# Low half of the second block's split of the transposed second norm moved from VectorE to TensorE and ScalarE

A Trainium2 kernel in raw Bass, reviewed for correctness before it was run.

## The reference

~~~python
import numpy as np
import jax
import jax.numpy as jnp
def _softmax(x, axis=-1):
    return jax.nn.softmax(x, axis=axis)
def _gelu(x):
    return jax.nn.gelu(x, approximate=True)
def _silu(x):
    return jax.nn.silu(x)
def _sigmoid(x):
    return jax.nn.sigmoid(x)
def _layernorm(x, axis=-1, eps=1e-05):
    m = jnp.mean(x, axis=axis, keepdims=True)
    v = jnp.var(x, axis=axis, keepdims=True)
    return (x - m) / jnp.sqrt(v + eps)
def _scatter_add(tgt, idx, src, axis=0):
    return tgt.at[idx].add(src)
def _segment_sum(src, seg, n):
    return jax.ops.segment_sum(src, seg, n)
kernel_name = 'mk_seq_preln_d1_jaxref_r8_60cff7'
def setup_inputs(seed: int=0):
    np.random.seed(seed)
    _w = jnp.asarray
    def _L0_attn_setup():
        import jax, jax.numpy as jnp
        import numpy as np
        D_MODEL, D_STATE, BATCH, SEQ_LEN = (128, 64, 4, 512)
        key = jax.random.key(seed)
        k1, k2, k3, k4 = jax.random.split(key, 4)
        x = jax.random.normal(k1, (BATCH, SEQ_LEN, D_MODEL), dtype=jnp.float32)
        A = jax.random.normal(k2, (D_STATE, D_STATE), dtype=jnp.float32) * 0.01
        B = jax.random.normal(k3, (D_STATE, D_MODEL), dtype=jnp.float32) * 0.01
        C = jax.random.normal(k4, (D_MODEL, D_STATE), dtype=jnp.float32) * 0.01
        D = jnp.ones((D_MODEL,), dtype=jnp.float32)
        return {'x': x, 'A': A, 'B': B, 'C': C, 'D': D}
    _L0_attn_in = _L0_attn_setup()
    def _L0_ffn_setup():
        import jax, jax.numpy as jnp
        import numpy as np
        B, S, H, F, E = (1, 256, 128, 256, 8)
        def _swiglu(x, wg, wu, wd):
            return jax.nn.silu(x @ wg.T) * (x @ wu.T) @ wd.T
        key = jax.random.key(seed)
        ks = jax.random.split(key, 8)
        sc = 1.0 / np.sqrt(H)
        scf = 1.0 / np.sqrt(F)
        return {'hidden_states': jax.random.normal(ks[0], (B, S, H), jnp.float32), 'gate_w': jax.random.normal(ks[1], (E, H), jnp.float32) * sc, 'shared_gate': jax.random.normal(ks[2], (F, H), jnp.float32) * sc, 'shared_up': jax.random.normal(ks[3], (F, H), jnp.float32) * sc, 'shared_down': jax.random.normal(ks[4], (H, F), jnp.float32) * scf, 'r_gate': jax.random.normal(ks[5], (E, F, H), jnp.float32) * sc, 'r_up': jax.random.normal(ks[6], (E, F, H), jnp.float32) * sc, 'r_down': jax.random.normal(ks[7], (E, H, F), jnp.float32) * scf}
    _L0_ffn_in = _L0_ffn_setup()
    _d = {'L0_attn_x': _L0_attn_in['x'], 'L0_attn_A': _L0_attn_in['A'], 'L0_attn_B': _L0_attn_in['B'], 'L0_attn_C': _L0_attn_in['C'], 'L0_attn_D': _L0_attn_in['D'], 'L0_ffn_gate_w': _L0_ffn_in['gate_w'], 'L0_ffn_shared_gate': _L0_ffn_in['shared_gate'], 'L0_ffn_shared_up': _L0_ffn_in['shared_up'], 'L0_ffn_shared_down': _L0_ffn_in['shared_down'], 'L0_ffn_r_gate': _L0_ffn_in['r_gate'], 'L0_ffn_r_up': _L0_ffn_in['r_up'], 'L0_ffn_r_down': _L0_ffn_in['r_down']}
    _x0 = _d['L0_attn_x']
    _d['L0_attn_x'] = jax.random.normal(jax.random.fold_in(jax.random.key(seed), 1), (16, 512, 128), dtype=_x0.dtype)
    del _x0
    return _d
def reference(L0_attn_x, L0_attn_A, L0_attn_B, L0_attn_C, L0_attn_D, L0_ffn_gate_w, L0_ffn_shared_gate, L0_ffn_shared_up, L0_ffn_shared_down, L0_ffn_r_gate, L0_ffn_r_up, L0_ffn_r_down):
    def _L0_attn_ref(x, A, B, C, D):
        import jax, jax.numpy as jnp
        import numpy as np
        D_MODEL, D_STATE, BATCH, SEQ_LEN = (128, 64, 4, 512)
        a = jnp.diagonal(A)
        Bu = jnp.einsum('sd,bld->lbs', B, x)
        def step(h, bu_t):
            h = a * h + bu_t
            return (h, h)
        h0 = jnp.zeros((x.shape[0], a.shape[0]), dtype=x.dtype)
        _, hs = jax.lax.scan(step, h0, Bu)
        y = jnp.einsum('ds,lbs->bld', C, hs) + D * x
        return y
    def _L0_ffn_ref(hidden_states, gate_w, shared_gate, shared_up, shared_down, r_gate, r_up, r_down):
        import jax, jax.numpy as jnp
        import numpy as np
        B, S, H, F, E = (1, 256, 128, 256, 8)
        def _swiglu(x, wg, wu, wd):
            return jax.nn.silu(x @ wg.T) * (x @ wu.T) @ wd.T
        b, s, h = hidden_states.shape
        x = hidden_states.reshape(-1, h)
        shared_out = _swiglu(x, shared_gate, shared_up, shared_down)
        logits = x @ gate_w.T
        top_id = jnp.argmax(logits, axis=-1)
        score = jax.nn.sigmoid(jnp.max(logits, axis=-1))
        xs = x * score[:, None]
        def body(acc, ws):
            wg, wu, wd, e = ws
            xe = jnp.where((top_id == e)[:, None], xs, 0.0)
            return (acc + _swiglu(xe, wg, wu, wd), None)
        acc0 = jnp.zeros_like(x)
        routed_out, _ = jax.lax.scan(body, acc0, (r_gate, r_up, r_down, jnp.arange(E)))
        return (shared_out + routed_out).reshape(b, s, h)
    x = L0_attn_x
    x = x + _L0_attn_ref(_layernorm(x, axis=-1), L0_attn_A, L0_attn_B, L0_attn_C, L0_attn_D)
    x = x + _L0_ffn_ref(_layernorm(x, axis=-1), L0_ffn_gate_w, L0_ffn_shared_gate, L0_ffn_shared_up, L0_ffn_shared_down, L0_ffn_r_gate, L0_ffn_r_up, L0_ffn_r_down)
    return x
_drawn_inputs = setup_inputs
def setup_inputs(seed=0):
    import zlib
    import numpy as np
    out = dict(_drawn_inputs(seed))
    spreads = {'L0_attn_D': (1.0, 0.2)}
    factors = {'L0_attn_A': 35.827, 'L0_attn_B': 4.788, 'L0_attn_C': 4.686}
    for name, (base, spread) in spreads.items():
        noise = np.random.default_rng([zlib.crc32(name.encode()), seed]).standard_normal(out[name].shape)
        drawn = base * np.exp(spread * noise) if base else spread * noise
        out[name] = jnp.asarray(drawn.astype(out[name].dtype))
    for name, factor in factors.items():
        out[name] = (out[name] * factor).astype(out[name].dtype)
    return out
~~~

## The kernel before

This version passed the check below.

Parts that the change does not touch are left out, as marked.

~~~python
from contextlib import ExitStack
import numpy as np
import concourse.bass as bass
from concourse import mybir
P = 128
F32 = mybir.dt.float32
F16 = mybir.dt.float16
I32 = mybir.dt.int32
ALU = mybir.AluOpType
ACT = mybir.ActivationFunctionType
AX = mybir.AxisListType.X
SH = 2
SLOTS = P * SH
ROW = 264
PITCH = 66
REGION = PITCH * P
BIG_EXPONENT = 0x7F800000
LN_EPS = 1e-5
X_SCALE = 256.0
W_SCALE = 1024.0
XRING = 12
IN_WEIGHTS = 8
XTRING = 4
ROUTE = 5
START = 3
LATE = 8
MIDDLE = 5
GROUP = 2
# ... lines 29 to 34 left out
def const_layout(E, GT, TILES):
    return columns((("identity", P), ("b_w", P // 2), ("c_w", P), ("a_col", 1), ("d_col", 1), ("router", E),
                    ("numbers", E), ("segment", E * (GT + 1)), ("region", E), ("ones_e", E),
                    ("round_up", E), ("tile_no", TILES)))
def after(engine, semaphore, count):
    if count > 0:
        engine.wait_ge(semaphore, count)
def block_kernel(nc, x, weights, consts, tri_ones, token_ids, pads, out):
    BATCH, SEQ, D = x.shape
    N = D // 2
    F = 2 * D
    EW = weights.shape[2] // F
    E = EW - 1
    FC = F // P
    T = BATCH * SEQ
    NT = T // P
    BT = SEQ // P
    PT = 2 * BT
    PAIRS = BATCH // 2
    BLOCKS = BATCH
    EARLY = BLOCKS - LATE
    FIRST = EARLY + MIDDLE
    WHOLE = NT // SH
    TILES = WHOLE + E - 1
    assert D == P and FC == 2 and SEQ == 512 and REGION % SLOTS == 0
    GT = GROUP * PT
    GROUPS = PAIRS // GROUP
    LAST = PAIRS - 1
# ... lines 63 to 69 left out
    table = nc.dram_tensor("table", (E * REGION + E * SLOTS, ROW), F32, kind="Internal").ap()
    with ExitStack() as ctx:
        def sb(name, shape, dtype=F32):
            return ctx.enter_context(nc.sbuf_tensor(name, shape, dtype))
        def sem(name):
            return ctx.enter_context(nc.semaphore(name))
# ... lines 76 to 79 left out
        row_top = rows[:, :, 2 * D + 1]
        n2T_hi = sb("n2T_hi", [P, T], F16)
        n2T_lo = sb("n2T_lo", [P, T], F16)
        w_split = sb("w_split", [P, 2, 2, EW, F], F16)
        w_full = sb("w_full", [P, 3, EW * F])
        w_line = w_full[:].rearrange("p k f -> p (k f)")
        const = sb("const", [P, CW])
        tri = sb("tri", [P, P], F16)
        ones = sb("ones", [P, P], F16)
        ids = sb("ids", [P, NT], I32)
        router_split = sb("router_split", [P, 2, E], F16)
        eps1 = sb("eps1", [P, 1])
        eps2 = sb("eps2", [P, 1])
        warm = sb("warm", [P, 1])
        ones_f = sb("ones_f", [3, P])
        d_diag = sb("d_diag", [P, P])
        w_max = sb("w_max", [P, 3])
        w_two = sb("w_two", [3, 1])
        w_diag = sb("w_diag", [3, 3])
        w_mul = sb("w_mul", [P, 3])
        l_scale = sb("l_scale", [P, 1])
        g_scale = sb("g_scale", [P, 1])
        h_scale = sb("h_scale", [P, 1])
        half = sb("half", [P, 1])
        stats1 = sb("stats1", [P, PT, 6])
        sums1 = [sb(f"sums1_{k}", [P, PT, 3]) for k in range(2)]
        gap1 = sb("gap1", [P, PT])
        gap_sq1 = sb("gap_sq1", [P, PT])
        var1 = [sb(f"var1_{k}", [P, PT]) for k in range(2)]
        sd1 = [sb(f"sd1_{k}", [P, PT]) for k in range(2)]
        r1 = [sb(f"r1_{k}", [P, PT]) for k in range(2)]
        nb1 = [sb(f"nb1_{k}", [P, PT]) for k in range(2)]
        n1 = sb("n1", [P, PT, D])
        n1T = [sb(f"n1T{b}", [P, SEQ]) for b in range(2)]
        h = sb("h", [P, SEQ])
        stats2 = sb("stats2", [P, PT, 6])
        sums2 = [sb(f"sums2_{k}", [P, PT, 3]) for k in range(2)]
# ... lines 117 to 123 left out
        first_top = sb("first_top", [P, GT])
        one_hot = [sb(f"one_hot{k}", [P, E, GT + 1], F16) for k in range(2)]
        before = [sb(f"before{k}", [P, E, GT + 1], F16) for k in range(2)]
        picked = sb("picked", [P, GT, E])
        tanh = sb("tanh", [P, XRING, SH])
# ... lines 129 to 149 left out
        silu = [n1T[0][:], n1T[1][:]]
        hid = [sb(f"hid{k}", [P, SEQ]) for k in range(4)]
        x_rings = (w_line[:, 0:IN_WEIGHTS * SH * ROW].rearrange("p (k s r) -> p k s r", k=IN_WEIGHTS, s=SH),
                   sb("x_ring", [P, XRING - IN_WEIGHTS, SH, ROW])[:])
        x_in = [x_rings[k // IN_WEIGHTS][:, k % IN_WEIGHTS] for k in range(XRING)]
        xT_hi = [sb(f"xT_hi{k}", [P, SLOTS], F16) for k in range(XTRING)]
        xT_lo = [sb(f"xT_lo{k}", [P, SLOTS], F16) for k in range(XTRING)]
        bank = [ctx.enter_context(nc.psum_tensor(f"bank{k}", [P, 512], F32)) for k in range(8)]
        identity = const[:, col["identity"]]
        b_w = const[:, col["b_w"]]
        c_w = const[:, col["c_w"]]
# ... lines 161 to 169 left out
        scratch = sb("scratch", [P, KEPT])
        gate_bank, up_bank, down_bank, tile_bank = (bank[0:2], bank[2:4], bank[4:6], bank[6:8])
        logit_bank = bank[7][:, bank7["logits"]]
        rank_bank = bank[7][:, bank7["ranks"]].rearrange("p (t e) -> p t e", t=GT)
        top_bank = bank[7][0:3, bank7["logits"]]
        two_bank = bank[7][:, bank7["two"]]
        count_bank = bank[7][:, 0:E]
        numbers = scratch[:, None, kept["numbers"]].to_broadcast([P, GT, E])
        segment = scratch[:, kept["segment"]]
        inverse = scratch[:, kept["inverse"]]
        w_top = scratch[0:3, kept["top"]]
        s_const, s_tri, s_ids = sem("consts_loaded"), sem("tri_loaded"), sem("ids_loaded")
        s_x = [sem(f"x_loaded{q}") for q in range(PAIRS)]
        s_w = [sem(f"weights_loaded{k}") for k in range(3)]
        s_eps, s_ones = sem("eps_set"), sem("ones_set")
        s_rowset, s_idset, s_dummy = sem("rows_cleared"), sem("row_ids_set"), sem("dummy_rows_stored")
        s_padded = sem("pads_stored")
        s_parked = sem("psum_constants_set")
        s_rhi, s_rlo = sem("router_hi_ready"), sem("router_lo_ready")
        s_wmax, s_wtop, s_wtwo = sem("weight_max_ready"), sem("weight_max_transposed"), sem("weight_powers_ready")
        s_diag, s_scale = sem("weight_diag_steps"), sem("scale_steps")
        s_whi, s_wlo = sem("weights_hi"), sem("weights_lo")
        s_bn1, s_agg1, s_var1, s_sd1 = sem("stats1_done"), sem("aggregate1_steps"), sem("var1_ready"), sem("sd1_ready")
        s_r1, s_nb1 = sem("r1_steps"), sem("nb1_ready")
        s_n1, s_t1, s_n1T, s_bu = sem("n1_ready"), sem("n1_transposed"), sem("n1T_ready"), sem("bu_ready")
        s_h, s_y, s_x1 = sem("h_ready"), sem("y_ready"), sem("x1_ready")
        s_ddiag = sem("d_diag_ready")
        s_bn2, s_agg2, s_var2, s_sd2 = sem("stats2_done"), sem("aggregate2_steps"), sem("var2_ready"), sem("sd2_ready")
        s_r2, s_nb2, s_n2 = sem("r2_steps"), sem("nb2_ready"), sem("n2_ready")
        s_t2, s_hi, s_lo = sem("n2_transposed"), sem("n2T_hi_ready"), sem("n2T_lo_ready")
        s_logit, s_route = sem("logits_ready"), sem("route_steps")
        s_carry, s_before = sem("carry_ready"), sem("before_ready")
        s_rank, s_picked, s_place = sem("ranks_ready"), sem("picked_ready"), sem("place_ready")
        s_tanh, s_score, s_scaled = sem("tile_tanh_ready"), sem("tile_score_ready"), sem("tile_scaled")
        s_scattered = [sem(f"rows_scattered{k}") for k in range(4)]
        s_first_rows = [sem(f"late_rows_scattered{k}") for k in range(4)]
        s_count, s_map = sem("expert_counts_ready"), sem("tile_map_steps")
        s_g, s_u, s_silu, s_hid = sem("sh_gate"), sem("sh_up"), sem("sh_silu"), sem("sh_hidden")
        s_o, s_base = sem("sh_down"), sem("sh_base")
        s_late = sem("sh_late_ready")
        s_out = sem("output_stored")
        s_xin = [sem(f"tile_loaded{k}") for k in range(XRING)]
        s_xt, s_xh, s_xl = sem("tile_transposed"), sem("tile_hi"), sem("tile_lo")
        r_g, r_u, r_silu, r_hid = sem("ro_gate"), sem("ro_up"), sem("ro_silu"), sem("ro_hidden")
        r_o, r_out = sem("ro_down"), sem("result_ready")
        s_stored = [sem(f"result_stored{k}") for k in range(XRING)]
        MAP = 24
        def block_of(b):
            return (b + LATE) % BLOCKS
        x_tiles = x.rearrange("b (t p) d -> p (b t) d", p=P)
# ... lines 220 to 222 left out
        def _(sp):
            def load_x(q):
                sp.dma_start(x1[:, PT * q:PT * (q + 1), :], x_tiles[:, PT * q:PT * (q + 1), :]).then_inc(s_x[q], 16)
            load_x(0)
            sp.dma_start(const[:], consts).then_inc(s_const, 16)
            load_x(1)
            sp.dma_start(w_full[:, 0, :], weights[0]).then_inc(s_w[0], 16)
# ... lines 230 to 239 left out
            def load_tile(j):
                k = j % XRING
                n = halves(j)
                after(sp, s_stored[k], stored(k, j))
                nc.sync.reg_load(row_reg[j % 2], tile_rows[0:1, j:j + 1])
                row = nc.sync.snap(row_reg[j % 2], min_val=0, max_val=E * (REGION + SLOTS) - P * n)
# ... lines 246 to 265 left out
        def _(pe):
            mm = nc.tensor.matmul
            def transpose_n1(q):
                for b in range(2):
                    pe.wait_ge(s_n1, q * 2 + b + 1)
                    after(pe, s_n1T, q * 2 + b - 1)
                    for t in range(BT):
                        last = nc.tensor.transpose(bank[b][:, P * t:P * (t + 1)], n1[:, BT * b + t, :], identity)
                    last.then_inc(s_t1, 1)
            def bu(q):
                after(pe, s_h, q)
                for b in range(2):
                    pe.wait_ge(s_n1T, q * 2 + b + 1)
                    last = mm(bank[2][N * b:N * (b + 1), :], b_w, n1T[b][:], start=True, stop=True)
                last.then_inc(s_bu, 1)
            def skip(q):
                if q == 0:
                    pe.wait_ge(s_ddiag, 1)
                after(pe, s_x1, q * 2)
                for b in range(2):
                    for t in range(BT):
                        mm(bank[3 + b][:, P * t:P * (t + 1)], n1T[b][:, P * t:P * (t + 1)], d_diag[:],
                           start=(t == 0), stop=False)
            def y(q):
                pe.wait_ge(s_h, q + 1)
                for t in range(BT):
                    for b in range(2):
                        last = mm(bank[3 + b][:, P * t:P * (t + 1)], h[N * b:N * (b + 1), P * t:P * (t + 1)],
                                  c_w[N * b:N * (b + 1), :], start=False, stop=(t == BT - 1))
                last.then_inc(s_y, 1)
            def transpose_n2(q, b):
                pe.wait_ge(s_n2, q * 2 + b + 1)
                after(pe, s_lo, q * 2 + b - 1)
                for t in range(BT):
                    i = q * PT + BT * b + t
                    last = nc.tensor.transpose(bank[5 + b][:, P * t:P * (t + 1)], n2[:, i, :], identity)
                last.then_inc(s_t2, 1)
            def logits(g):
                if g == 0:
                    pe.wait_ge(s_rlo, 1)
                    pe.wait_ge(s_parked, 2)
                pe.wait_ge(s_lo, (g + 1) * GROUP * 2)
                after(pe, s_before, g)
                for t in range(GT):
                    i = g * GT + t
                    tok = slice(i * P, (i + 1) * P)
                    o = logit_bank[:, E * t:E * (t + 1)]
                    mm(o, n2T_hi[:, tok], router_split[:, 0, :], start=True, stop=False)
                    mm(o, n2T_hi[:, tok], router_split[:, 1, :], start=False, stop=False)
                    last = mm(o, n2T_lo[:, tok], router_split[:, 0, :], start=False, stop=True)
                last.then_inc(s_logit, 1)
            def ranks(g):
                if g == 0:
                    pe.wait_ge(s_tri, 32)
                pe.wait_ge(s_before, g + 1)
                after(pe, s_picked, g)
                mm(rank_bank, tri[:], one_hot[g % 2][:, :, 1:GT + 1].rearrange("p e t -> p t e"), start=True, stop=False)
                mm(rank_bank, ones[:], before[g % 2][:, :, 0:GT].rearrange("p e t -> p t e"),
                   start=False, stop=True).then_inc(s_rank, 1)
            def counts():
                pe.wait_ge(s_picked, GROUPS)
                mm(count_bank, ones[:], before[(GROUPS - 1) % 2][:, :, GT], start=True, stop=True).then_inc(s_count, 1)
            def weight_top():
                pe.wait_ge(s_wmax, 3)
                nc.tensor.transpose(top_bank, w_max[:], identity).then_inc(s_wtop, 1)
            def weight_two():
                pe.wait_ge(s_ones, 1)
                pe.wait_ge(s_diag, 4)
                mm(two_bank, ones_f[:], w_diag[:], start=True, stop=True).then_inc(s_wtwo, 1)
            def shared_gate_up(b):
                tok = slice(block_of(b) * SEQ, (block_of(b) + 1) * SEQ)
                pe.wait_ge(s_lo, block_of(b) + 1)
                for c in range(FC):
                    f = slice(P * c, P * (c + 1))
                    for kind, banks, used, done in ((0, gate_bank, s_silu, s_g), (1, up_bank, s_hid, s_u)):
                        after(pe, used, b * FC + (c - FC + 1))
                        if b == 0 and c == 1 and kind == 1:
                            pe.wait_ge(s_x1, LAST * 2 + 1)
                        o = banks[c][:]
                        mm(o, w_split[:, 0, kind, 0, f], n2T_hi[:, tok], start=True, stop=False)
                        mm(o, w_split[:, 0, kind, 0, f], n2T_lo[:, tok], start=False, stop=False)
                        mm(o, w_split[:, 1, kind, 0, f], n2T_hi[:, tok], start=False, stop=True).then_inc(done, 1)
            def shared_down(b):
                par = b % 2
                pe.wait_ge(s_hid, b * FC + FC)
                after(pe, s_base, min(b - 1, EARLY))
                after(pe, s_late, b - 1 - EARLY)
                for t in range(BT):
                    tok = slice(P * t, P * (t + 1))
                    o = down_bank[par][:, tok]
                    for c in range(FC):
                        f = slice(P * c, P * (c + 1))
                        last = mm(o, hid[2 * par + c][:, tok], w_full[:, 2, f], start=(c == 0), stop=(c == FC - 1))
                last.then_inc(s_o, 1)
            def transpose_tile(j):
                pe.wait_ge(s_scaled, j + 1)
                after(pe, s_xl, j - 1)
                for s in range(halves(j)):
                    last = nc.tensor.transpose(tile_bank[j % 2][:, P * s:P * (s + 1)], x_in[j % XRING][:, s, D:2 * D], identity)
                last.then_inc(s_xt, 1)
            w_flat = w_split[:].rearrange("p h k e f -> p (h k e f)")
# ... lines 367 to 375 left out
            def routed_gate_up(j):
# ... lines 377 to 380 left out
                for kind, banks, used, done in ((0, gate_bank, r_silu, r_g), (1, up_bank, r_hid, r_u)):
                    after(pe, used, j - 1)
                    for c in range(FC):
                        o = banks[j % 2][:, w * c:w * (c + 1)]
                        mm(o, w_of(kind, e, 0, c), xT_hi[k][:, 0:w], start=True, stop=False)
                        mm(o, w_of(kind, e, 0, c), xT_lo[k][:, 0:w], start=False, stop=False)
                        last = mm(o, w_of(kind, e, 1, c), xT_hi[k][:, 0:w], start=False, stop=True)
                    last.then_inc(done, 1)
            def routed_down(j):
                pe.wait_ge(r_hid, j + 1)
                after(pe, r_out, j - 1)
                for s in range(halves(j)):
                    o = down_bank[j % 2][:, P * s:P * (s + 1)]
                    for c in range(FC):
                        slot = slice(width(j) * c + P * s, width(j) * c + P * (s + 1))
                        last = mm(o, hid[j % 4][:, slot], down_of(j, c), start=(c == 0), stop=(c == FC - 1))
                last.then_inc(r_o, 1)
            pe.wait_ge(s_const, 16)
            for s in range(-1, PAIRS):
                if s >= 1:
                    transpose_n2(s - 1, 0)
                if s >= 0:
                    y(s)
                if s >= 1:
                    transpose_n2(s - 1, 1)
                if s == 1:
                    weight_two()
                if s < LAST:
                    transpose_n1(s + 1)
                    bu(s + 1)
                    skip(s + 1)
                if s == 0:
                    weight_top()
                if s >= 2 and s % GROUP == 0:
                    logits(s // GROUP - 1)
                if 3 <= s < LAST and s % GROUP == 1:
                    ranks(s // GROUP - 1)
            pe.wait_ge(s_wlo, 2)
            pe.wait_ge(s_n1T, PAIRS * 2)
            pe.wait_ge(s_h, PAIRS)
            for b in range(FIRST):
                shared_gate_up(b)
                if b == 1:
                    pe.wait_ge(s_w[2], 16)
                    pe.wait_ge(s_x1, PAIRS * 2)
                if b == 4:
                    logits(GROUPS - 1)
                if b == 5:
                    ranks(GROUPS - 1)
                if b >= 1:
                    shared_down(b - 1)
                if b == 1:
                    ranks(GROUPS - 2)
                if b == 3:
                    pe.wait_ge(s_base, 2)
                    transpose_n2(LAST, 0)
                    transpose_n2(LAST, 1)
                if b == 6:
                    counts()
# ... lines 440 to 474 left out
        def _(act):
            run = nc.scalar.activation
            def std1(q):
                act.wait_ge(s_var1, q + 1)
                after(act, s_r1, q - 1)
                run(sd1[q % 2][:], var1[q % 2][:], ACT.Sqrt, bias=eps1[:, 0:1], scale=1.0 / D).then_inc(s_sd1, 1)
            def std2(q):
                act.wait_ge(s_var2, q + 1)
                after(act, s_r2, q - 1)
                run(sd2[q % 2][:], var2[q % 2][:], ACT.Sqrt, bias=eps2[:, 0:1],
                    scale=X_SCALE ** -2 / D).then_inc(s_sd2, 1)
            def norm1(q):
                act.wait_ge(s_nb1, q + 1)
                after(act, s_t1, q * 2)
                for t in range(PT):
                    last = run(n1[:, t, :], x1[:, q * PT + t, :], ACT.Identity, bias=nb1[q % 2][:, t:t + 1],
                               scale=r1[q % 2][:, t:t + 1])
                    if t % BT == BT - 1:
                        last.then_inc(s_n1, 1)
            def copy_n1T(q, b):
                act.wait_ge(s_t1, q * 2 + b + 1)
                after(act, s_y, q)
                run(n1T[b][:], bank[b][:], ACT.Copy).then_inc(s_n1T, 1)
            def norm2(q, b):
                act.wait_ge(s_nb2, q + 1)
                for t in range(BT * b, BT * (b + 1)):
                    i = q * PT + t
                    last = run(n2[:, i, :], x1[:, i, :], ACT.Identity, bias=nb2[q % 2][:, t:t + 1],
                               scale=r2[q % 2][:, t:t + 1])
                last.then_inc(s_n2, 1)
            def split_hi(q, b):
                act.wait_ge(s_t2, q * 2 + b + 1)
                tok = slice((q * 2 + b) * SEQ, (q * 2 + b + 1) * SEQ)
                run(n2T_hi[:, tok], bank[5 + b][:], ACT.Copy).then_inc(s_hi, 1)
            def router_hi():
                act.wait_ge(s_scale, 2)
                run(router_split[:, 0, :], router_f, ACT.Copy, scale=w_mul[:, 0:1]).then_inc(s_rhi, 1)
            def shared_weights_hi(k):
                act.wait_ge(s_scale, 2)
                run(w_split[:, 0, k, 0, :], w_full[:, k, 0:F], ACT.Copy, scale=w_mul[:, 1 + k:2 + k]).then_inc(s_whi, 1)
            def routed_weights_hi(k):
                run(w_split[:, 0, k, 1:EW, :], w_full[:, k, F:].rearrange("p (e f) -> p e f", e=E), ACT.Copy,
                    scale=w_mul[:, 1 + k:2 + k]).then_inc(s_whi, 1)
            def shared_silu(s, c):
                act.wait_ge(s_g, s + 1)
                after(act, s_hid, s - 1)
                run(silu[c], gate_bank[c][:], ACT.Silu, scale=g_scale[:, 0:1]).then_inc(s_silu, 1)
            def late_base(b):
                n = block_of(b)
                act.wait_ge(s_o, b + 1)
                if b == EARLY:
                    for k in range(4):
                        act.wait_ge(s_first_rows[k], 16 * LATE * BT // 4)
                run(x1[:, n * BT:(n + 1) * BT, :], down_bank[b % 2][:].rearrange("p (t d) -> p t d", t=BT),
                    ACT.Copy).then_inc(s_late, 1)
            act.wait_ge(s_eps, 3)
            run(warm[:], eps1[:], ACT.Sqrt)
            for s in range(-2, PAIRS):
                if -1 <= s < LAST:
                    norm1(s + 1)
                if s + 2 < PAIRS and s != -1:
                    std1(s + 2)
                if -1 <= s < LAST:
                    copy_n1T(s + 1, 0)
                if s >= 1:
                    split_hi(s - 1, 0)
                if -1 <= s < LAST:
                    copy_n1T(s + 1, 1)
                if s == -1:
                    std1(1)
                if s >= 1:
                    split_hi(s - 1, 1)
                if s == LAST:
                    shared_silu(0, 0)
                    shared_silu(1, 1)
                if s >= 0:
                    std2(s)
                if 0 <= s < LAST:
                    norm2(s, 0)
                    norm2(s, 1)
                if s == 1:
                    router_hi()
                if 1 <= s < 3:
                    shared_weights_hi(s - 1)
            def tile_score(j):
                tiles = range(j, min(j + 2, TILES))
                k = j % XRING
                of = slice(k, k + len(tiles))
                tops = x_rings[k // IN_WEIGHTS][:, k % IN_WEIGHTS:k % IN_WEIGHTS + len(tiles)]
                n = halves(j)
                for i in tiles:
                    act.wait_ge(s_xin[i % XRING], 16 * (i // XRING + 1))
                run(tanh[:, of, 0:n], tops[:, :, 0:n, 2 * D + 1], ACT.Tanh, scale=l_scale[:, 0:1]).then_inc(s_tanh, 1)
                act.wait_ge(s_tanh, j // 2 + 1)
                run(score[:, of, 0:n], tanh[:, of, 0:n], ACT.Identity, bias=half[:, 0:1], scale=0.5).then_inc(s_score, 1)
            def tile_scale(j):
                k = j % XRING
                act.wait_ge(s_score, j // 2 + 1)
                for s in range(halves(j)):
                    last = run(x_in[k][:, s, D:2 * D], x_in[k][:, s, D:2 * D], ACT.Copy, scale=score[:, k, s:s + 1])
                last.then_inc(s_scaled, 1)
            def tile_hi(j):
                act.wait_ge(s_xt, j + 1)
                after(act, r_u, j - XTRING + 1)
                w = width(j)
                run(xT_hi[j % XTRING][:, 0:w], tile_bank[j % 2][:, 0:w], ACT.Copy).then_inc(s_xh, 1)
            def routed_silu(j):
                act.wait_ge(r_g, j + 1)
                after(act, r_hid, j - 1)
                w = FC * width(j)
                run(silu[j % 2][:, 0:w], gate_bank[j % 2][:, 0:w], ACT.Silu, scale=g_scale[:, 0:1]).then_inc(r_silu, 1)
            for b in range(1, FIRST):
                shared_silu(b * FC, 0)
                shared_silu(b * FC + 1, 1)
                if b in (1, 2):
                    norm2(LAST, b - 1)
                if b == 3:
                    split_hi(LAST, 0)
                    split_hi(LAST, 1)
                if b in (4, 5):
                    routed_weights_hi(b - 4)
# ... lines 596 to 606 left out
            late_base(FIRST - 1)
            act.wait_ge(s_hid, FIRST * FC)
            for j in range(TILES):
                if j < START:
# ... lines 611 to 617 left out
                if j >= START:
                    routed_silu(j)
            act.wait_ge(r_hid, TILES)
            for b in range(FIRST, BLOCKS + 1):
                if b < BLOCKS:
# ... lines 623 to 627 left out
        def _(dve):
            v = nc.vector
            def norm1_stats(q):
# ... lines 631 to 634 left out
                dve.wait_ge(s_bn1, q + 1)
                after(dve, s_sd1, q - 1)
                v.tensor_tensor(out=gap1[:], in0=stats1[:, :, 1], in1=stats1[:, :, 4],
                                op=ALU.subtract).then_inc(s_agg1, 1)
                v.tensor_tensor(out=sums1[q % 2][:], in0=stats1[:, :, 0:3], in1=stats1[:, :, 3:6],
                                op=ALU.add).then_inc(s_agg1, 1)
# ... lines 641 to 646 left out
            def norm1_scales(q):
                dve.wait_ge(s_sd1, q + 1)
                after(dve, s_n1, (q - 1) * 2)
                v.reciprocal(r1[q % 2][:], sd1[q % 2][:]).then_inc(s_r1, 1)
                dve.wait_ge(s_r1, q + 1)
                v.scalar_tensor_tensor(out=nb1[q % 2][:], in0=sums1[q % 2][:, :, 1], scalar=-0.5, in1=r1[q % 2][:],
                                       op0=ALU.mult, op1=ALU.mult).then_inc(s_nb1, 1)
            def scan(q):
                dve.wait_ge(s_bu, q + 1)
                after(dve, s_y, q)
                v.tensor_tensor_scan(h[:], a_col.to_broadcast([P, SEQ]), bank[2][:], 0.0,
                                     ALU.mult, ALU.add).then_inc(s_h, 1)
            def residual(q):
                dve.wait_ge(s_y, q + 1)
                for b in range(2):
                    own = x1[:, q * PT + b * BT:q * PT + (b + 1) * BT, :]
                    v.tensor_tensor(out=own, in0=bank[3 + b][:].rearrange("p (t d) -> p t d", t=BT),
                                    in1=own, op=ALU.add).then_inc(s_x1, 1)
                dve.wait_ge(s_x1, q * 2 + 2)
# ... lines 666 to 668 left out
                dve.wait_ge(s_bn2, q + 1)
                after(dve, s_sd2, q - 1)
                v.tensor_tensor(out=gap2[:], in0=stats2[:, :, 1], in1=stats2[:, :, 4],
                                op=ALU.subtract).then_inc(s_agg2, 1)
                v.tensor_tensor(out=sums2[q % 2][:], in0=stats2[:, :, 0:3], in1=stats2[:, :, 3:6],
                                op=ALU.add).then_inc(s_agg2, 1)
                dve.wait_ge(s_agg2, 3 * q + 1)
                v.scalar_tensor_tensor(out=gap_sq2[:], in0=gap2[:], scalar=D / 4.0, in1=gap2[:],
                                       op0=ALU.mult, op1=ALU.mult).then_inc(s_agg2, 1)
                dve.wait_ge(s_agg2, 3 * q + 3)
                v.tensor_tensor(out=var2[q % 2][:], in0=gap_sq2[:], in1=sums2[q % 2][:, :, 2],
                                op=ALU.add).then_inc(s_var2, 1)
            def norm2_scales(q):
                dve.wait_ge(s_sd2, q + 1)
                after(dve, s_n2, (q - 1) * 2)
                v.reciprocal(r2[q % 2][:], sd2[q % 2][:]).then_inc(s_r2, 1)
                dve.wait_ge(s_r2, q + 1)
                v.scalar_tensor_tensor(out=nb2[q % 2][:], in0=sums2[q % 2][:, :, 1], scalar=-0.5, in1=r2[q % 2][:],
                                       op0=ALU.mult, op1=ALU.mult).then_inc(s_nb2, 1)
            def split_lo(q):
                for b in range(2):
                    tok = slice((q * 2 + b) * SEQ, (q * 2 + b + 1) * SEQ)
                    dve.wait_ge(s_hi, q * 2 + b + 1)
                    v.tensor_tensor(out=n2T_lo[:, tok], in0=bank[5 + b][:], in1=n2T_hi[:, tok],
                                    op=ALU.subtract).then_inc(s_lo, 1)
            def route(g):
                step = g * ROUTE
                lg = logit_bank.rearrange("p (t e) -> p t e", t=GT)
                tops = row_top[:, g * GT:(g + 1) * GT]
                hot = one_hot[g % 2][:, :, 1:GT + 1]
                if g == 0:
                    dve.wait_ge(s_rowset, 1)
                dve.wait_ge(s_logit, g + 1)
                v.tensor_reduce(tops, lg, AX, ALU.max).then_inc(s_route, 1)
                dve.wait_ge(s_route, step + 1)
                v.tensor_tensor(out=is_top[:], in0=lg, in1=tops[:, :, None].to_broadcast([P, GT, E]),
                                op=ALU.is_equal).then_inc(s_route, 1)
                dve.wait_ge(s_route, step + 2)
                v.tensor_tensor(out=is_top[:], in0=numbers, in1=is_top[:], op=ALU.mult).then_inc(s_route, 1)
                dve.wait_ge(s_route, step + 3)
# ... lines 709 to 727 left out
            def router_max():
                dve.wait_ge(s_const, 16)
                v.tensor_reduce(w_max[:, 0:1], router_f, AX, ALU.max, apply_absolute_value=True).then_inc(s_wmax, 1)
                v.tensor_copy(scratch[:, kept["numbers"]], const[:, col["numbers"]]).then_inc(s_parked, 1)
                v.tensor_copy(segment, const[:, col["segment"]]).then_inc(s_parked, 1)
                v.tensor_scalar(one_hot[0][:, :, 0], region_of, 1.0 / P, None, ALU.mult).then_inc(s_carry, 1)
                v.tensor_scalar(d_diag[:], identity, d_col, None, ALU.mult).then_inc(s_ddiag, 1)
            def weight_max(k):
                dve.wait_ge(s_w[k], 16)
                v.tensor_reduce(w_max[:, 1 + k:2 + k], w_full[:, k, :], AX, ALU.max,
                                apply_absolute_value=True).then_inc(s_wmax, 1)
            def powers_of_two():
                dve.wait_ge(s_wtop, 1)
# ... lines 741 to 746 left out
                dve.wait_ge(s_diag, 3)
                v.tensor_scalar(w_diag[:], identity[0:3, 0:3], w_two[:, 0:1], None, ALU.mult).then_inc(s_diag, 1)
            def scales():
                dve.wait_ge(s_wtwo, 1)
# ... lines 751 to 756 left out
            def router_lo():
                dve.wait_ge(s_rhi, 1)
                v.scalar_tensor_tensor(out=router_split[:, 1, :], in0=router_f, scalar=w_mul[:, 0:1],
                                       in1=router_split[:, 0, :], op0=ALU.mult, op1=ALU.subtract).then_inc(s_rlo, 1)
            def shared_weights_lo(k):
                dve.wait_ge(s_whi, k + 1)
                v.scalar_tensor_tensor(out=w_split[:, 1, k, 0, :], in0=w_full[:, k, 0:F], scalar=w_mul[:, 1 + k:2 + k],
                                       in1=w_split[:, 0, k, 0, :], op0=ALU.mult, op1=ALU.subtract).then_inc(s_wlo, 1)
            def routed_weights_lo(k):
                dve.wait_ge(s_whi, 2 + k + 1)
                v.scalar_tensor_tensor(out=w_split[:, 1, k, 1:EW, :],
                                       in0=w_full[:, k, F:].rearrange("p (e f) -> p e f", e=E),
                                       scalar=w_mul[:, 1 + k:2 + k], in1=w_split[:, 0, k, 1:EW, :],
                                       op0=ALU.mult, op1=ALU.subtract).then_inc(s_wlo, 1)
            def shared_hidden(s, c, b):
                dve.wait_ge(s_u, s + 1)
# ... lines 773 to 902 left out
            def tile_lo(j):
# ... lines 904 to 906 left out
                v.tensor_tensor(out=xT_lo[j % XTRING][:, 0:w], in0=tile_bank[j % 2][:, 0:w], in1=xT_hi[j % XTRING][:, 0:w],
                                op=ALU.subtract).then_inc(s_xl, 1)
            def routed_hidden(j):
                dve.wait_ge(r_u, j + 1)
# ... lines 911 to 941 left out
        def _(pool):
# ... lines 943 to 953 left out
            def keep_step(i):
# ... lines 955 to 962 left out
                if q < PAIRS and turn == 8:
                    pool.wait_ge(s_t2, 2 * q + 1)
                if q < PAIRS and turn == 10:
                    pool.wait_ge(s_y, q + 2)
# ... lines 967 to 998 left out
def kernel(L0_attn_x, L0_attn_A, L0_attn_B, L0_attn_C, L0_attn_D, L0_ffn_gate_w, L0_ffn_shared_gate,
# ... lines 1000 to 1003 left out
    BATCH, SEQ, D = x.shape
    tokens = BATCH * SEQ
    E = L0_ffn_gate_w.shape[0]
    F = L0_ffn_shared_gate.shape[0]
# ... lines 1008 to 1020 left out
    for name, value in (
            ("identity", np.eye(P)), ("b_w", np.asarray(L0_attn_B).T), ("c_w", np.concatenate([cT, cT], axis=0)),
            ("a_col", np.tile(np.diagonal(np.asarray(L0_attn_A)), 2)[:, None]), ("d_col", np.asarray(L0_attn_D)[:, None]),
# ... lines 1024 to 1040 left out
    args = {n: nc.dram_tensor(f"in_{n}", a.shape, mybir.dt.from_np(a.dtype), kind="ExternalInput").ap()
            for n, a in arrays.items()}
    out = nc.dram_tensor("out", (tokens + len(pads), D), F32, kind="ExternalOutput").ap()
# ... lines 1044 to 1047 left out
~~~

## The change

The fp16 remainder `n2T_lo` of each pair's second block no longer takes a VectorE subtract. TensorE adds minus the fp16 high half to the transposed fp32 values still in `bank[6]`, through a negated identity, and ScalarE copies the difference out as fp16. VectorE keeps the first block of each pair and both blocks of the last pair. `s_lo` becomes one semaphore for each block of a pair, so that before the last pair each producer has its own count.

~~~diff
--- before.py
+++ after.py
@@ -92,8 +92,9 @@
         eps2 = sb("eps2", [P, 1])
         warm = sb("warm", [P, 1])
         ones_f = sb("ones_f", [3, P])
         d_diag = sb("d_diag", [P, P])
+        minus_one = sb("minus_one", [P, P], F16)
         w_max = sb("w_max", [P, 3])
         w_two = sb("w_two", [3, 1])
         w_diag = sb("w_diag", [3, 3])
         w_mul = sb("w_mul", [P, 3])
@@ -195,9 +196,11 @@
         s_h, s_y, s_x1 = sem("h_ready"), sem("y_ready"), sem("x1_ready")
         s_ddiag = sem("d_diag_ready")
         s_bn2, s_agg2, s_var2, s_sd2 = sem("stats2_done"), sem("aggregate2_steps"), sem("var2_ready"), sem("sd2_ready")
         s_r2, s_nb2, s_n2 = sem("r2_steps"), sem("nb2_ready"), sem("n2_ready")
-        s_t2, s_hi, s_lo = sem("n2_transposed"), sem("n2T_hi_ready"), sem("n2T_lo_ready")
+        s_t2, s_hi = sem("n2_transposed"), sem("n2T_hi_ready")
+        s_lo = [sem("n2T_lo_first_ready"), sem("n2T_lo_second_ready")]
+        s_minus, s_rest = sem("minus_one_ready"), sem("n2T_rest_ready")
         s_logit, s_route = sem("logits_ready"), sem("route_steps")
         s_carry, s_before = sem("carry_ready"), sem("before_ready")
         s_rank, s_picked, s_place = sem("ranks_ready"), sem("picked_ready"), sem("place_ready")
         s_tanh, s_score, s_scaled = sem("tile_tanh_ready"), sem("tile_score_ready"), sem("tile_scaled")
@@ -294,18 +297,25 @@
                                   c_w[N * b:N * (b + 1), :], start=False, stop=(t == BT - 1))
                 last.then_inc(s_y, 1)
             def transpose_n2(q, b):
                 pe.wait_ge(s_n2, q * 2 + b + 1)
-                after(pe, s_lo, q * 2 + b - 1)
+                after(pe, s_lo[b], q)
                 for t in range(BT):
                     i = q * PT + BT * b + t
                     last = nc.tensor.transpose(bank[5 + b][:, P * t:P * (t + 1)], n2[:, i, :], identity)
                 last.then_inc(s_t2, 1)
+            def rest_n2(q):
+                if q == 0:
+                    pe.wait_ge(s_minus, 1)
+                pe.wait_ge(s_hi, q * 2 + 2)
+                mm(bank[6][:], minus_one[:], n2T_hi[:, (q * 2 + 1) * SEQ:(q * 2 + 2) * SEQ],
+                   start=False, stop=True, skip_group_check=True).then_inc(s_rest, 1)
             def logits(g):
                 if g == 0:
                     pe.wait_ge(s_rlo, 1)
                     pe.wait_ge(s_parked, 2)
-                pe.wait_ge(s_lo, (g + 1) * GROUP * 2)
+                pe.wait_ge(s_lo[0], (g + 1) * GROUP)
+                pe.wait_ge(s_lo[1], (g + 1) * GROUP)
                 after(pe, s_before, g)
                 for t in range(GT):
                     i = g * GT + t
                     tok = slice(i * P, (i + 1) * P)
@@ -333,9 +343,9 @@
                 pe.wait_ge(s_diag, 4)
                 mm(two_bank, ones_f[:], w_diag[:], start=True, stop=True).then_inc(s_wtwo, 1)
             def shared_gate_up(b):
                 tok = slice(block_of(b) * SEQ, (block_of(b) + 1) * SEQ)
-                pe.wait_ge(s_lo, block_of(b) + 1)
+                pe.wait_ge(s_lo[block_of(b) % 2], block_of(b) // 2 + 1)
                 for c in range(FC):
                     f = slice(P * c, P * (c + 1))
                     for kind, banks, used, done in ((0, gate_bank, s_silu, s_g), (1, up_bank, s_hid, s_u)):
                         after(pe, used, b * FC + (c - FC + 1))
@@ -408,8 +418,10 @@
                 if s < LAST:
                     transpose_n1(s + 1)
                     bu(s + 1)
                     skip(s + 1)
+                if 1 <= s < LAST:
+                    rest_n2(s - 1)
                 if s == 0:
                     weight_top()
                 if s >= 2 and s % GROUP == 0:
                     logits(s // GROUP - 1)
@@ -419,8 +431,10 @@
             pe.wait_ge(s_n1T, PAIRS * 2)
             pe.wait_ge(s_h, PAIRS)
             for b in range(FIRST):
                 shared_gate_up(b)
+                if b == 0:
+                    rest_n2(LAST - 1)
                 if b == 1:
                     pe.wait_ge(s_w[2], 16)
                     pe.wait_ge(s_x1, PAIRS * 2)
                 if b == 4:
@@ -505,8 +519,11 @@
             def split_hi(q, b):
                 act.wait_ge(s_t2, q * 2 + b + 1)
                 tok = slice((q * 2 + b) * SEQ, (q * 2 + b + 1) * SEQ)
                 run(n2T_hi[:, tok], bank[5 + b][:], ACT.Copy).then_inc(s_hi, 1)
+            def rest_lo(q):
+                act.wait_ge(s_rest, q + 1)
+                run(n2T_lo[:, (q * 2 + 1) * SEQ:(q * 2 + 2) * SEQ], bank[6][:], ACT.Copy).then_inc(s_lo[1], 1)
             def router_hi():
                 act.wait_ge(s_scale, 2)
                 run(router_split[:, 0, :], router_f, ACT.Copy, scale=w_mul[:, 0:1]).then_inc(s_rhi, 1)
             def shared_weights_hi(k):
@@ -529,8 +546,11 @@
                     ACT.Copy).then_inc(s_late, 1)
             act.wait_ge(s_eps, 3)
             run(warm[:], eps1[:], ACT.Sqrt)
             for s in range(-2, PAIRS):
+                if s == -1:
+                    act.wait_ge(s_const, 16)
+                    run(minus_one[:], identity, ACT.Copy, scale=-1.0).then_inc(s_minus, 1)
                 if -1 <= s < LAST:
                     norm1(s + 1)
                 if s + 2 < PAIRS and s != -1:
                     std1(s + 2)
@@ -548,8 +568,10 @@
                     shared_silu(0, 0)
                     shared_silu(1, 1)
                 if s >= 0:
                     std2(s)
+                if s >= 1:
+                    rest_lo(s - 1)
                 if 0 <= s < LAST:
                     norm2(s, 0)
                     norm2(s, 1)
                 if s == 1:
@@ -685,13 +707,13 @@
                 dve.wait_ge(s_r2, q + 1)
                 v.scalar_tensor_tensor(out=nb2[q % 2][:], in0=sums2[q % 2][:, :, 1], scalar=-0.5, in1=r2[q % 2][:],
                                        op0=ALU.mult, op1=ALU.mult).then_inc(s_nb2, 1)
             def split_lo(q):
-                for b in range(2):
+                for b in range(2 if q == LAST else 1):
                     tok = slice((q * 2 + b) * SEQ, (q * 2 + b + 1) * SEQ)
                     dve.wait_ge(s_hi, q * 2 + b + 1)
                     v.tensor_tensor(out=n2T_lo[:, tok], in0=bank[5 + b][:], in1=n2T_hi[:, tok],
-                                    op=ALU.subtract).then_inc(s_lo, 1)
+                                    op=ALU.subtract).then_inc(s_lo[b], 1)
             def route(g):
                 step = g * ROUTE
                 lg = logit_bank.rearrange("p (t e) -> p t e", t=GT)
                 tops = row_top[:, g * GT:(g + 1) * GT]
~~~

## The check

The check is the build for the chip, then a run in the instruction-level simulator with its race detector on. The run must end, and the outputs must be finite and agree with the reference within bounds. The ways it can end:

A. it passes
B. a data race: two accesses to the same memory (SBUF, PSUM or DRAM) that nothing orders, a PSUM bank conflict among them
C. a semaphore race: a wait that different increments can meet, or an increment or clear that is not ordered with a wait and can change what the wait sees
D. deadlock or hang: instructions wait on each other for ever, whether the build finds the cycle, the simulator stops, or the run times out
E. NaN or inf turns up in an output or on the way
F. wrong values: finite, but they differ from the reference by more than the check allows
G. a read of memory that was never written or still holds another tile's data, or an access out of bounds
H. the build refuses the kernel: no space, an operand or instruction that the hardware rules do not allow, or a check of the builder such as low-precision accumulation
I. the chip stops the program with an error

## The review, before the run

Sizes: PAIRS = 8, LAST = 7, BLOCKS = 16, FIRST = 13, BT = 4, GT = 16.

**Order on `bank[6]`.** `transpose_n2(q, 1)` writes it and `split_hi(q, 1)` reads it. `rest_n2` waits `s_hi >= q * 2 + 2` before writing, and `rest_lo` waits `s_rest >= q + 1` before reading. The next transpose waits `after(pe, s_lo[b], q)`. Every pair of accesses is ordered. For LAST, VectorE reads the bank after `s_hi >= 16`, and `logits(GROUPS - 1)` waits for 8 on both counts before routed tiles use it.

**Semaphore counts.** `s_lo[0]` gets 8 increments from VectorE. `s_lo[1]` gets 7 from ScalarE and 1 from VectorE. The VectorE one follows the seventh through `transpose_n2(7, 1)`, `s_t2` and `s_hi`, so no wait can be met by the wrong increment. Block 8 waits for 5 on the even count, block 9 for 5 on the odd, and block 15 for 8. These match. `s_rest` and `rest_lo` both run for q = 0..6.

**Deadlock.** In trip s, PE reaches `rest_n2(s - 1)` after `skip(s + 1)`, which needs `residual(s)`. ScalarE reaches `rest_lo(s - 1)` after `std2(s)`, which already needs that pair's variance. At s = 7, `rest_lo(6)` waits on PE work after `shared_gate_up(0)`. That needs `s_x1 >= 15` and nothing later on ScalarE. No cycle is visible; the VectorE main loop is hidden.

**Operands.** `minus_one` is −I in fp16 (`scale=-1.0` on `identity`), gated by `s_const` and `s_minus`. It costs 256 bytes per partition. The output is 512 fp32 columns, one bank. The values are about 256 times a normalised number, safe in fp16, and x − hi is exact in fp32.

**Accumulation, the least trusted place.** `rest_n2` issues one matmul over all of `bank[6][:]` with `start=False`. It adds only where the written-bit is set and overwrites elsewhere. The Trainium skill's PSUM page says that a matmul with the first flag clears the bits of the whole 2 KiB bank on the quadrants it writes, not only those of its own columns.

The bank was filled by four separate `nc.tensor.transpose(bank[5 + b][:, P * t:P * (t + 1)], ...)` calls. None passes a start argument, so each is presumably a self-contained group with start set. Then:
- t = 0 sets bits 0–127;
- t = 1 clears the bank and sets 128–255;
- t = 2 clears the bank and sets 256–383;
- t = 3 clears the bank and sets 384–511.

The data of all four survive, which is why the old VectorE subtract worked. Only the last 128 columns still have their bit. `rest_n2` therefore subtracts there but writes −hi over columns 0–383.

`skip` shows the rule being respected elsewhere: `start=(t == 0)` opens the bank once for four column slices. The transposes have no such treatment. `skip_group_check=True` turns off the check of accumulation groups for this matmul, so that check will not object.

**Consequence.** For three tiles of four in blocks 1, 3, …, 13, lo = −hi, which is 2688 of 8192 tokens. In `shared_gate_up`, W_hi·hi + W_hi·lo cancels and only W_lo·hi remains, so the shared expert's output nearly vanishes. `logits` cancels the same way, so the argmax and score are arbitrary. All values stay finite, routed counts still sum to the token count, and the error is far beyond rounding.

The forecast rests on the transpose's default start flag. If a transpose cleared only its own columns' bits, the change would be exact.

Chances: A 0.24, B 0.03, C 0.02, D 0.04, E 0.01, F 0.61, G 0.01, H 0.03, I 0.01.

Forecast: F

## The result

The version gave wrong values.

~~~text
output 0 (16, 512, 128): relative error 1.911e-01 (under 2e-2 is asked for); farthest at (1, 179, 113): -2.559140920639038 for 1.2662811279296875
~~~

## The repair

A later version passed the same check. Against the failing version:

~~~diff
--- before.py
+++ after.py
@@ -295,19 +295,23 @@
                     for b in range(2):
                         last = mm(bank[3 + b][:, P * t:P * (t + 1)], h[N * b:N * (b + 1), P * t:P * (t + 1)],
                                   c_w[N * b:N * (b + 1), :], start=False, stop=(t == BT - 1))
                 last.then_inc(s_y, 1)
             def transpose_n2(q, b):
                 pe.wait_ge(s_n2, q * 2 + b + 1)
                 after(pe, s_lo[b], q)
                 for t in range(BT):
                     i = q * PT + BT * b + t
-                    last = nc.tensor.transpose(bank[5 + b][:, P * t:P * (t + 1)], n2[:, i, :], identity)
+                    o = bank[5 + b][:, P * t:P * (t + 1)]
+                    if b == 0:
+                        last = nc.tensor.transpose(o, n2[:, i, :], identity)
+                    else:
+                        last = mm(o, n2[:, i, :], identity, start=(t == 0), stop=(t == BT - 1))
                 last.then_inc(s_t2, 1)
             def rest_n2(q):
                 if q == 0:
                     pe.wait_ge(s_minus, 1)
                 pe.wait_ge(s_hi, q * 2 + 2)
                 mm(bank[6][:], minus_one[:], n2T_hi[:, (q * 2 + 1) * SEQ:(q * 2 + 2) * SEQ],
                    start=False, stop=True, skip_group_check=True).then_inc(s_rest, 1)
             def logits(g):
                 if g == 0:
~~~

## Why

The fault lies between two pieces of code on `bank[6]`. `transpose_n2(q, 1)` fills it with four calls of `nc.tensor.transpose(bank[5 + b][:, P * t:P * (t + 1)], n2[:, i, :], identity)`. `rest_n2(q)` then issues one matmul over `bank[6][:]` with `start=False`, which is meant to add −hi to all 512 columns.

A matmul without the start flag adds only where the written-bit of the column is set, and overwrites where it is clear. The Trainium skill's PSUM page says that a starting matmul clears those bits over the whole 2 KiB bank on the quadrants it writes. It clears no data.

If each transpose starts its own group, the order is as follows:
- t = 0 sets the bits of columns 0–127.
- t = 1 clears the bank's bits and sets 128–255.
- t = 2 clears them and sets 256–383.
- t = 3 clears them and sets 384–511.

All four blocks of data are still there, so `split_hi` reads a correct hi. `rest_n2` then subtracts in columns 384–511 and writes plain −hi over columns 0–383. `rest_lo` copies that into `n2T_lo`.

With lo = −hi, the first two terms of `shared_gate_up`, W_hi·hi and W_hi·lo, cancel. The same cancellation in `logits` leaves only hi times the low half of the router, so expert and score are wrong too. On this account the damage covers 384 tokens in each of the blocks 1, 3, …, 13: 7 × 384 = 2688 of 8192. Every number stays finite.

The message agrees. Its farthest point is (1, 179, 113). Batch 1 is block 1, that is q = 0 and b = 1. Position 179 lies in t = 1, inside the overwritten columns.

The version before used the same transposes and passed, because VectorE read the data of `bank[6]` and no matmul accumulated onto it.

The line of the repair that matters is `last = mm(o, n2[:, i, :], identity, start=(t == 0), stop=(t == BT - 1))`. The product with the identity is the same transpose. Only t = 0 clears the bits. The other three find their columns clear, overwrite them and set their bits. All 512 columns are then marked when `rest_n2` arrives, and it subtracts everywhere.

This is a cure, since `rest_n2` itself is unchanged, `skip_group_check=True` included. The name `o` only tidies the code. The `b == 0` branch keeps the old transposes, rightly, because no matmul accumulates onto what they leave in `bank[5]`: ScalarE and VectorE read it, and `shared_down` later opens groups of its own there.

The evidence leaves one point open. The repair replaces the transpose by a matmul and changes the start flags in the same line. A second account also fits the message, although the PSUM page reports that on the chip an fp32 transpose sets its bits: that these transposes leave no written-bits at all. Then all four column blocks, 3584 tokens, would hold −hi. The farthest point lies in the damaged part under both accounts. A list of the wrong tokens would decide: correct positions 384–511 in batch 1 would favour the first. That is not run. Under either account the cause is that the bits were not set across the bank when `rest_n2` accumulated.

## On a chip

The chip would very likely give wrong numbers too, without any error, provided that `nc.tensor.transpose` issues each call with the start flag, which the code does not show. This rests on the Trainium skill's PSUM page, which reports as measured that a starting matmul clears the bits of the whole bank and that an fp32 transpose sets the bits of its own outputs. The kernel was not run on a chip.

## The review in hindsight

The review was right in letter and, as far as the evidence shows, in cause. The deciding step was to ask what bits the four transposes leave behind: "Only the last 128 columns still have their bit. `rest_n2` therefore subtracts there but writes −hi over columns 0–383." It also used `skip`, with `start=(t == 0)`, as the pattern that the transposes lacked, and the repair takes over that very flag. Its list of damaged blocks and columns contains the farthest point of the message.

There is one small gap. It offered a single alternative, "If a transpose cleared only its own columns' bits, the change would be exact," and left out a transpose that sets no bits. In that case the kernel would be wrong too. The result alone does not exclude it, though the PSUM page's measurement of fp32 transposes on the chip speaks against it.

## What to carry to other kernels

When a matmul with `start=False` is added onto a PSUM bank that used to be only read, work out the written-bits and not just the data: which instruction cleared them last, and over which columns and quadrants they are set. Several starting matmuls on different columns of one bank, over the same partitions, leave all their data but only the last one's bits, so a bank that reads correctly can still be wrong to accumulate onto. Where such slices are accumulated onto after the later ones have been written, check for each bank and quadrant that the start flag stands on the first matmul issued there and not on the later slices, and that each later slice has columns of its own; or else that VectorE set the region to 0 first and no matmul on it has the start flag. Look twice where `skip_group_check=True` stands beside such an accumulation.
